# A change to a kernel

A Trainium2 kernel in raw Bass. Each change is traced through the code before it is run; then its result is given, and at the end why.

## The inputs

From the reference program:

~~~python
kernel_name = 'mk_gnn_resnorm_d2_gnn_r8_b22fe6'
~~~

The reference program's inputs, by name, type and shape:

~~~text
x: float32 [6250, 128]
src: int32 [200000]
dst: int32 [200000]
edge_attr_128: float32 [200000, 128]
L0_gnn_global_feats: float32 [256, 64]
L0_gnn_W: float32 [128, 320]
L1_gnn_W1: float32 [128, 128]
L1_gnn_b1: float32 [128]
L1_gnn_g1: float32 [128]
L1_gnn_bt1: float32 [128]
L1_gnn_We1: float32 [256, 128]
L1_gnn_be1: float32 [128]
L1_gnn_We2: float32 [128, 1]
L1_gnn_be2: float32 [1]
L1_gnn_Wn1: float32 [128, 128]
L1_gnn_bn1: float32 [128]
L1_gnn_Wn2: float32 [128, 1]
L1_gnn_bn2: float32 [1]
L1_gnn_Wg: float32 [256, 128]
L1_gnn_bg: float32 [128]
L1_gnn_g2: float32 [128]
L1_gnn_bt2: float32 [128]
~~~

## The kernel

This version passes the check below. Parts that the changes do not touch are left out, as marked.

~~~python
from contextlib import ExitStack
import concourse.bass as bass
from concourse import mybir
F32 = mybir.dt.float32
BF16 = mybir.dt.bfloat16
I32 = mybir.dt.int32
ALU = mybir.AluOpType
ACT = mybir.ActivationFunctionType
AX = mybir.AxisListType
DVE = mybir.EngineType.DVE
SP = mybir.EngineType.SP
P = 128
J = 4
CHUNK = P * J
W0 = 64
W = 40
PARTS = 3
WP = W * PARTS
WIN_ROWS = WP + 3
REGS = 16
LN_EPS = 1e-5
BANK = 512
def gnn_pair(nc, n_nodes, n_edges, io):
    n_chunks = -(-n_edges // CHUNK)
    last_start = n_edges - CHUNK
    repeated = (n_chunks * CHUNK - n_edges) // J
# ... lines 27 to 30 left out
    columns = padded + W0
    dst_rows = padded + -(-WIN_ROWS // PARTS)
    n_pairs = -(-n_chunks // 2)
    GB = 4
    n_groups = -(-n_blocks // GB)
    blocks_of = [min(GB, n_blocks - GB * g) for g in range(n_groups)]
# ... lines 37 to 43 stand in the diff
        def sb(name, shape, dt=F32):
            return ctx.enter_context(nc.sbuf_tensor(name, shape, dt))
# ... lines 46 to 51 stand in the diff
        gate_h = sums[:, 1, :]
        x_rows = sb("x_rows", [P, n_blocks, P])
        x_rows_flat = x_rows[:, :, :].rearrange("p b f -> p (b f)")
        x1_rows = sb("x1_rows", [P, n_blocks, P])
        h_cols = sb("h_cols", [P, padded])
        ring = sb("ring", [P, 21 * BANK])
        edge_ring = ring[:, 0:V_SLOTS * SUPER * J * P].rearrange("p (s c j f) -> p s c j f", s=V_SLOTS, c=SUPER, j=J)
# ... lines 59 to 66 left out
        chunk_dst = early_temp(row_groups * CHUNK).bitcast(I32).rearrange("p (g e) -> p g e", g=row_groups)
        starts = early_temp(row_groups * P)
# ... lines 69 to 75 left out
        lane_dst = sb("lane_dst", [P, n_chunks, J])
        extent = sb("extent", [P, row_groups, 2])
        widest = sb("widest", [1, 2])
        widest_i = sb("widest_i", [1, 1], I32)
        ident = sb("ident", [P, P])
        ident_b = sb("ident_b", [P, P], BF16)
        ones = sb("ones", [P, P])
        ones_b = sb("ones_b", [P, P], BF16)
# ... lines 84 to 89 stand in the diff
        w_edge = sb("w_edge", [P, P])
        w_glob = sb("w_glob", [64, P])
        glob_col = sb("glob_col", [64, 1])
        glob = sb("glob", [64, PARTS])
        w1 = sb("w1", [P, P])
        we1_src = sb("we1_src", [P, P])
# ... lines 96 to 101 left out
        bias_rest = early_temp(3 * P)[0:PARTS, :].rearrange("p (v f) -> p v f", v=3)
        bias_b = early_temp(PARTS * 3 * P // 2)[0:PARTS, :].bitcast(BF16).rearrange("p (k v f) -> p k v f", k=PARTS, v=3)
        bias_parts = sb("bias_parts", [PARTS, 3, P], BF16)
        inv_count = sb("inv_count", [P, n_blocks])
        wide = {n: sb(n + "_all", [P, P]) for n in ("g1", "bt1", "we2", "g2", "bt2")}
        behind = ring[:, V_SLOTS * SUPER * J * P:]
# ... lines 108 to 115 stand in the diff
        pad_rows = sb("pad_rows", [(dst_rows - padded) * PARTS, P], BF16)
        shift = sb("shift", [P, 1])
        far_dst = sb("far_dst", [P, J])
        far_src = sb("far_src", [P, J], I32)
        far_token = sb("far_token", [P, J], I32)
# ... lines 121 to 128 left out
        def temp(cols, dt=F32, depth=2):
            a = ring[:, at[0]:at[0] + cols * depth]
# ... lines 131 to 133 left out
        GC = GB * P
        pre = temp(GC)
        soft = temp(GC)
        y1 = temp(GC)
        x1_cols = temp(GC)
        z1 = temp(GC)
        rest = temp(GC)
# ... lines 141 to 144 left out
        END_SLOTS = SRC_SLOTS
        mix_rows = x_rows
        src_out = temp(2 * GC, depth=SRC_SLOTS)
        last_z = src_out[:, :, 0:GC]
        last_y = src_out[:, :, GC:2 * GC]
        dst_at = at[0]
# ... lines 151 to 160 stand in the diff
        bank = [ctx.enter_context(nc.psum_tensor(f"bank{i}", [P, BANK], F32)) for i in range(8)]
        const_bank = bank[7]
# ... lines 163 to 168 stand in the diff
                names[name] = sem("s_" + name)
            return names[name]
        def need(eng, name, n):
            if n >= 0:
                eng.wait_ge(done(name), n + 1)
        def loaded(eng, name, n=1):
            eng.wait_ge(done(name), 16 * n)
        def slot_uses(k, slots):
            return (n_groups - k + slots - 1) // slots
        def whole_blocks(g):
            return blocks_of[g] - (1 if g == n_groups - 1 and tail_nodes else 0)
        def out_dmas(k, end):
            return sum((whole_blocks(g) > 0) + (whole_blocks(g) < blocks_of[g]) for g in range(k, end, 2))
        def block_cols(g):
            return slice(g * GC, g * GC + blocks_of[g] * P)
        def chunk_start(c):
            return min(c * CHUNK, last_start)
        edge_rows = io["edge_attr_128"]
        def edges_of(c, n):
            s = chunk_start(c)
            return edge_rows[s:s + n * CHUNK, :].rearrange("(c p j) f -> p c (j f)", c=n, j=J)
# ... lines 190 to 194 left out
        slot_total = [0] * V_SLOTS
        super_ready = []
        for s in range(n_supers):
            slot_total[s % V_SLOTS] += 16 * len(super_loads(s))
            super_ready.append(slot_total[s % V_SLOTS])
        edge_in = [sem(f"s_edge_in{i}") for i in range(V_SLOTS)]
        gather_in = [sem(f"s_gather_in{i}") for i in range(G_SLOTS)]
        window_in = [sem(f"s_window_in{i}") for i in range(Q_SLOTS // Q_BATCH)]
        def window_batch(c):
            k = c // Q_BATCH
# ... lines 205 to 210 stand in the diff
                for out, v, hot in zip(outs, values, hots):
                    last = eng.matmul(out, hot[:, j, :], v[:, j, :], start=(j == 0), stop=(j == J - 1), skip_group_check=True)
            return last
        def edge_counts(eng, out, hots):
            half = hots.bitcast(BF16).rearrange("p c j (w t) -> p c j w t", t=2)
            for j in range(J):
                last = eng.matmul(out, ones_b[:, :], half[:, :, j, :, 1], start=(j == 0), stop=(j == J - 1), skip_group_check=True)
            return last
        def make_onehot(eng, out, dst, rows):
            return eng.tensor_tensor(out, iota1[:, :].unsqueeze(1).to_broadcast([P, rows, W0]),
                                     dst.unsqueeze(2).to_broadcast([P, rows, W0]), ALU.is_equal)
        def make_onehot3(eng, out, dst):
            return eng.tensor_tensor(out, iota3_p.unsqueeze(1).to_broadcast([P, J, WP]),
                                     dst.unsqueeze(2).to_broadcast([P, J, WP]), ALU.is_equal)
        def turn_onehot3(eng, out, hot):
            for j in range(J):
                last = eng.transpose(out[:, j, :], hot[:, j, :], ident_b[:, :])
            return last
        def dst_part(eng, out, hot_t, win):
            for j in range(J):
                last = eng.matmul(out[:, j, :], hot_t[:, j, :], win, start=True, stop=True, skip_group_check=True)
            return last
        def add_src_part(eng, out, rows_):
            return eng.tensor_tensor(out, out, rows_[:, :, 0:P], ALU.add)
        def edge_dots(eng, out, hid):
            for j in range(J):
                last = eng.scalar_tensor_tensor(hid[:, j, :], hid[:, j, :], 0.0, wide["we2"][:, :], ALU.max,
                                                ALU.mult, accum_out=out[:, j:j + 1])
            return last
        def weigh(eng, out, dst, wt):
            for j in range(J):
                last = eng.tensor_scalar(out[:, j, :], iota1_p, dst[:, j:j + 1], wt[:, j:j + 1], ALU.is_equal, ALU.mult)
            return last
        def weighted_sums(eng, out, rows_, hot):
            for j in range(J):
                last = eng.matmul(out, rows_[:, j, P:2 * P], hot[:, j, :], start=(j == 0), stop=(j == J - 1))
            return last
# ... lines 248 to 256 left out
        def further_windows(eng, layer, body):
            width = (W0, W)[layer]
            need(eng, "widest", 0)
            reach_all = eng.value_load(widest_i[0:1, 0:1], min_val=0, max_val=n_nodes - 1)
            with eng.If(reach_all > width - 1):
                count = eng.alloc_register(f"item{layer}")
                eng.reg_mov(count, 0)
                with eng.Fori(0, n_chunks) as c:
                    first = eng.value_load(start_row[0:1, bass.ds(c, 1)], min_val=0, max_val=n_nodes - 1)
                    end = eng.value_load(end_row[0:1, bass.ds(c, 1)], min_val=0, max_val=n_nodes)
                    with eng.If(first + width < end):
                        with eng.Fori(first + width, end, width) as start:
                            eng.reg_add(count, count, 1)
                            body(eng.snap(count, min_val=1, max_val=1 << 20), c, start,
# ... lines 271 to 282 stand in the diff
            return min(2, n_chunks - 2 * q) * W0
        def hot_slots(q):
            first = 2 * (q % HOT_PAIRS)
            return slice(first, first + min(2, n_chunks - 2 * q))
        def pair_bank(q):
            return bank[(2, 3, 6)[q % 3]]
        def pair_out(q):
            return pair_bank(q)[:, 0:4 * W0].rearrange("p (t k w) -> p t k w", t=2, k=2)
        block = ctx.enter_context(nc.Block())
        @block.sync
        def _(eng):
            for g in range(row_groups):
                n = min(P, n_chunks - g * P)
# ... lines 296 to 301 stand in the diff
                    k = c - s * SUPER
                    eng.dma_start(edge_ring[:, s % V_SLOTS, k:k + n, :, :].rearrange("p c j f -> p c (j f)"),
                                  edges_of(c, n)).then_inc(edge_in[s % V_SLOTS], 16)
            def far_edges(item, c, start, first):
                row = eng.value_load(edge_row[0:1, bass.ds(c, 1)], min_val=0, max_val=last_start // J)
# ... lines 307 to 312 left out
            def src_table_out(g):
# ... lines 314 to 316 left out
                eng.dma_start(src_table[g * GC:g * GC + nb * P, :].rearrange("(b p) f -> p b f", p=P),
                              src_out[:, g % SRC_SLOTS, 0:nb * 2 * P].rearrange("p (b f) -> p b f", b=nb)).then_inc(done(f"src_table{g % SRC_SLOTS}"), 16)
            def dst_table_out(g):
                nb = blocks_of[g]
                need(eng, "part2", g)
                eng.dma_start(dst_table[g * GC * PARTS:(g * GC + nb * P) * PARTS, :].rearrange("(b p s) f -> p b (s f)", p=P, s=PARTS),
                              dst_out[:, g % 2, 0:nb * PARTS * P].rearrange("p (b f) -> p b f", b=nb)).then_inc(done(f"dst_table{g % 2}"), 16)
            run_stages(n_groups, [(0, src_table_out), (DST_AT - NORM2_AT - 2, dst_table_out)])
# ... lines 325 to 335 stand in the diff
            def far_window(item, c, start, first):
                row = eng.snap(start * PARTS, min_val=0, max_val=PARTS * n_nodes)
                eng.wait_ge(done("far_acc2"), item)
                eng.dma_start(window[:, 0, :], dst_table[bass.ds(row, WIN_ROWS), :]).then_inc(done("far_window"), 16)
            need(eng, "hidden", n_chunks - 1)
            further_windows(eng, 1, far_window)
            for g in range(n_groups):
# ... lines 343 to 346 left out
                if full:
                    eng.dma_start(io["out"][g * GC:g * GC + full * P, :].rearrange("(b p) f -> p b f", p=P),
# ... lines 349 to 351 left out
            for k in range(2):
                loaded(eng, f"out{k}", out_dmas(k, n_groups))
        @block.gpsimd
        def _(eng):
            eng.memset(ident[:, :], 0.0).then_inc(done("blank"), 1)
            eng.memset(ident_b[:, :], 0.0).then_inc(done("blank"), 1)
            eng.memset(ones[:, :], 1.0)
# ... lines 359 to 362 left out
            eng.iota(iota_i[:, :], pattern=[[1, W], [0, PARTS]], base=0, channel_multiplier=0)
            eng.iota(iota1_i[:, :], pattern=[[1, W0]], base=0, channel_multiplier=0)
            eng.iota(edge_row[:, :], pattern=[[P, n_chunks]], base=0, channel_multiplier=0).then_inc(done("blank"), 1)
            need(eng, "blank", 2)
            for m in (ident, ident_b):
                last = eng.affine_select(out=m[:, :], in_=m[:, :], compare_op=ALU.not_equal, fill=1.0, base=0,
                                         pattern=[[-1, P]], channel_multiplier=1)
            last.then_inc(done("constants"), 1)
# ... lines 371 to 390 left out
            loaded(eng, "small", N_SMALL)
            loaded(eng, "x_rows", 2 if tail_nodes else 1)
            run_stages(n_groups, [(2, residual), (NORM2_AT, gain)])
            loaded(eng, "lane_src")
            for k in range(min(SRC_SLOTS, n_groups)):
                loaded(eng, f"src_table{k}", slot_uses(k, SRC_SLOTS))
            need(eng, "res", n_groups - 1)
            for c in range(n_chunks):
                need(eng, "wsum", c - G_SLOTS)
                if c == own_slots:
                    need(eng, "part2", n_groups - 1)
                for j in range(J):
                    t = c * J + j
                    eng.indirect_dma_start(gathered(c)[:, j, :], None, src_table,
                                           bass.IndirectOffsetOnAxis(ap=lane_src[:, t:t + 1], axis=0)).then_inc(gather_in[c % G_SLOTS], 16)
# ... lines 406 to 411 left out
            need(eng, "wsum", n_chunks - 1)
            further_windows(eng, 1, far_gather)
            need(eng, "acc2_all", 0)
            def apart(g):
                cols = block_cols(g)
                need(eng, "mix_mul", g - 2)
                eng.tensor_tensor(soft[:, g % 2, 0:blocks_of[g] * P], aggr[:, cols], h_cols[:, cols], ALU.subtract).then_inc(done("apart"), 1)
# ... lines 419 to 424 left out
            run_stages(n_groups, [(1, mix_mul), (0, apart)])
            for g in range(n_groups):
# ... lines 427 to 436 left out
        def _(eng):
            def load(dst, src):
                eng.dma_start(dst, src).then_inc(done("small"), 16)
            small = [
# ... lines 441 to 447 left out
                (be2_all[:, :], io["L1_gnn_be2"].rearrange("(a k) -> a k", a=1).partition_broadcast(P)),
                (bias[:, 0, :], io["L1_gnn_b1"].rearrange("(a k) -> a k", a=1).partition_broadcast(PARTS)),
                (bias[:, 1, :], io["L1_gnn_be1"].rearrange("(a k) -> a k", a=1).partition_broadcast(PARTS)),
                (wide["g1"][:, :], io["L1_gnn_g1"].rearrange("(a k) -> a k", a=1).partition_broadcast(P)),
                (wide["bt1"][:, :], io["L1_gnn_bt1"].rearrange("(a k) -> a k", a=1).partition_broadcast(P)),
                (wide["we2"][:, :], io["L1_gnn_We2"].rearrange("k a -> a k").partition_broadcast(P)),
                (wide["g2"][:, :], io["L1_gnn_g2"].rearrange("(a k) -> a k", a=1).partition_broadcast(P)),
                (wide["bt2"][:, :], io["L1_gnn_bt2"].rearrange("(a k) -> a k", a=1).partition_broadcast(P)),
            ]
            assert len(small) == N_SMALL
            for dst, src in small:
                load(dst, src)
# ... lines 460 to 465 stand in the diff
                eng.dma_start(lane_src[:, :], io["src_by_lane"]).then_inc(done("lane_src"), 16)
            eng.preload_act_table_set("natural_log_exp_and_others")
# ... lines 468 to 473 stand in the diff
                if q == max(n_pairs - LATE_PAIRS, 0):
                    late_loads()
                need(eng, "pair_mm", q)
                need(eng, "pair_turn", q - 2)
                r = pair_nodes(q)
                eng.activation(pair_rows[0:r, q % 2, :], bank[q % 2][0:r, 0:P], ACT.Copy).then_inc(done("pair_rows"), 1)
                if q and q % GROUP_EVERY == 0 and q // GROUP_EVERY <= n_groups:
                    xw_out(q // GROUP_EVERY - 1)
            for g in range(min((n_pairs - 1) // GROUP_EVERY, n_groups), n_groups):
                xw_out(g)
            def far_rows(item, c, start, first):
                eng.wait_ge(done("far_mm"), item)
                eng.activation(pair_rows[0:W0, 0, :], pair_sums_of(0), ACT.Copy).then_inc(done("far_rows"), 1)
# ... lines 487 to 508 left out
            def norm1_act(g):
                need(eng, "offset1", g)
                last = None
                for b in range(DVE_BLOCKS, blocks_of[g]):
                    last = eng.activation(x1_rows[:, g * GB + b, :], y1[:, g % 2, b * P:(b + 1) * P], ACT.Identity,
                                          bias=offset[:, g % 2, b:b + 1], scale=rstd[:, g % 2, b:b + 1])
                if last is None:
                    eng.sem_inc(done("norm1_act"), 1)
                else:
                    last.then_inc(done("norm1_act"), 1)
            def x1_turned(g):
# ... lines 520 to 522 left out
                eng.activation(x1_cols[:, g % 2, 0:n], bank[1][:, 0:n], ACT.Copy).then_inc(done("x1_cols"), 1)
            def relu(g):
                nb = blocks_of[g]
                need(eng, "offset", g)
                if g >= SRC_SLOTS:
                    loaded(eng, f"src_table{g % SRC_SLOTS}", g // SRC_SLOTS)
                o = src_out[:, g % SRC_SLOTS, 0:nb * 2 * P].rearrange("p (b f) -> p b f", b=nb)[:, :, P:2 * P]
                eng.activation(o, z1[:, g % 2, 0:nb * P].rearrange("p (b f) -> p b f", b=nb), ACT.Relu).then_inc(done("relu"), 1)
            def h_turned(g):
                n = blocks_of[g] * P
                need(eng, "h_turn", g)
                if g == 0:
                    need(eng, "xw_mm", n_groups - 1)
                eng.activation(h_cols[:, block_cols(g)], bank[3][:, 0:n], ACT.Copy).then_inc(done("h_cols"), 1)
            def src_rows(g):
                nb = blocks_of[g]
                need(eng, "src_mm", g)
                if g >= SRC_SLOTS:
                    loaded(eng, f"src_table{g % SRC_SLOTS}", g // SRC_SLOTS)
                o = src_out[:, g % SRC_SLOTS, 0:nb * 2 * P].rearrange("p (b f) -> p b f", b=nb)[:, :, 0:P]
                eng.activation(o, bank[4][:, 0:nb * P].rearrange("p (b f) -> p b f", b=nb), ACT.Copy).then_inc(done("src_rows"), 1)
            def part(g, k):
                return dst_out[:, g % 2, 0:blocks_of[g] * PARTS * P].rearrange("p (b s f) -> p b s f", s=PARTS, f=P)[:, :, k, :]
            def part0(g):
                nb = blocks_of[g]
                need(eng, "dst_mm", g)
                if g >= 2:
                    loaded(eng, f"dst_table{g % 2}", g // 2)
                eng.activation(part(g, 0), bank[5][:, 0:nb * P].rearrange("p (b f) -> p b f", b=nb), ACT.Copy).then_inc(done("part0"), 1)
            def part1(g):
                nb = blocks_of[g]
                need(eng, "rest", g)
                eng.activation(part(g, 1), rest[:, g % 2, 0:nb * P].rearrange("p (b f) -> p b f", b=nb), ACT.Copy).then_inc(done("part1"), 1)
            run_stages(n_groups, [
                (4, norm1_act), (NORM2_AT + 2, h_turned), (4, x1_turned), (1, softplus),
# ... lines 558 to 567 stand in the diff
                eng.activation(weight[:, c % 4, :], logit[:, c % 4, :], ACT.Sigmoid, bias=be2_all[:, 0:1]).then_inc(done("weight"), 1)
                if c % GROUP_EVERY == GROUP_EVERY // 2 and 0 < c // GROUP_EVERY <= n_groups:
                    gate_h_out(c // GROUP_EVERY - 1)
            def gate_h_out(g):
                need(eng, "gate_h_mm", g)
# ... lines 573 to 584 stand in the diff
            def gate(g):
                n = blocks_of[g] * P
                need(eng, "gate_logit", g)
                eng.activation(pre[:, g % 2, 0:n], pre[:, g % 2, 0:n], ACT.Sigmoid).then_inc(done("gate"), 1)
            def mix_out(g):
                nb = blocks_of[g]
                need(eng, "mix_turn", g)
                eng.activation(mix_rows[:, g * GB:g * GB + nb, :].rearrange("p b f -> p (b f)"), bank[2 + g % 2][:, 0:nb * P],
                               ACT.Copy).then_inc(done("mix_rows"), 1)
            run_stages(n_groups, [(0, gate), (3, mix_out)])
            eng.preload_act_table_set("natural_log_exp_and_others")
            need(eng, "moments3", n_groups - 1)
# ... lines 597 to 600 left out
            def out_norm(g):
                need(eng, "mix_rows", g)
                need(eng, "res2", g - END_SLOTS)
                for b in range(blocks_of[g]):
                    k = g * GB + b
                    last = eng.activation(last_z[:, g % END_SLOTS, b * P:(b + 1) * P], mix_rows[:, k, :], ACT.Identity,
                                          bias=offset_all[:, k:k + 1], scale=rstd_all[:, k:k + 1])
                last.then_inc(done("out_norm"), 1)
            run_stages(n_groups, [
                (2, lambda g: inverse_std(g, "moments4", rstd2, moments2, "rstd4", "out_rows")), (0, out_norm)])
        @block.tensor
        def _(eng):
            need(eng, "constants", 0)
            for g in range(row_groups):
                n = min(P, n_chunks - g * P)
                for k in range(2):
# ... lines 617 to 622 stand in the diff
                       skip_group_check=True).then_inc(done("glob_mm"), 1)
            def xw(g):
                nb = blocks_of[g]
                if g == 0:
                    loaded(eng, "x_cols")
                    need(eng, "bias_parts", 0)
                need(eng, "xw", g - 2)
                for b in range(nb):
                    o = bank[4 + g % 2][:, b * P:(b + 1) * P]
                    n0 = (g * GB + b) * P
                    eng.matmul(o, h_cols[:, n0:n0 + P], w_node[:, :], start=True, stop=False)
                    last = eng.matmul(o, ones_b[0:PARTS, :], bias_parts[:, 2, :], start=False, stop=True)
                last.then_inc(done("xw_mm"), 1)
            def pair_mm(q):
                chunks = range(2 * q, min(2 * q + 2, n_chunks))
                s = 2 * q // SUPER
                if 2 * q % SUPER == 0:
                    eng.wait_ge(edge_in[s % V_SLOTS], super_ready[s])
# ... lines 641 to 643 left out
                edge_sums(eng, [pair_sums_of(c) for c in chunks],
                          [edge_ring[:, s % V_SLOTS, c % SUPER, :, :] for c in chunks],
# ... lines 646 to 648 left out
            def pair_turn(q):
# ... lines 650 to 652 left out
                if q % GROUP_EVERY == GROUP_EVERY - 1 and q // GROUP_EVERY < n_groups:
                    xw(q // GROUP_EVERY)
            run_stages(n_pairs, [(0, pair_mm), (1, pair_turn)])
            for g in range(min(n_pairs // GROUP_EVERY, n_groups), n_groups):
# ... lines 657 to 667 left out
            def per_block(g, out, lhs, rhs, added=None, turn=False):
                for b in range(blocks_of[g]):
                    o = out[:, b * P:(b + 1) * P]
                    if turn:
                        last = eng.transpose(o, lhs(b), ident[:, :])
                    else:
                        last = eng.matmul(o, lhs(b), rhs, start=True, stop=added is None)
                        if added is not None:
                            last = eng.matmul(o, ones_b[0:PARTS, :], bias_parts[:, added, :], start=False, stop=True)
                return last
            def mean_mm(g):
                need(eng, "pre", g - 1)
                for b in range(g * GB, g * GB + blocks_of[g]):
                    last = eng.matmul(count_out[:, b:b + 1], sums[0:1, 1, b * P:(b + 1) * P], ones[0:1, 0:1],
                                      start=True, stop=True, skip_group_check=True)
                last.then_inc(done("count_mm"), 1)
                per_block(g, bank[0], lambda b: sums[:, 0, (g * GB + b) * P:(g * GB + b + 1) * P], w_edge[:, :]).then_inc(done("mean_mm"), 1)
            def x1_turn(g):
# ... lines 686 to 688 left out
                per_block(g, bank[1], lambda b: x1_rows[:, g * GB + b, :], None, turn=True).then_inc(done("x1_turn"), 1)
# ... lines 690 to 693 left out
            def h_turn(g):
                need(eng, "relu", g)
                need(eng, "h_cols", g - 1)
                per_block(g, bank[3], lambda b: src_out[:, g % SRC_SLOTS, b * 2 * P + P:(b + 1) * 2 * P], None, turn=True).then_inc(done("h_turn"), 1)
            def h_block(g, b):
                return h_cols[:, (g * GB + b) * P:(g * GB + b + 1) * P]
            def src_mm(g):
                need(eng, "h_cols", g)
                need(eng, "src_rows", g - 1)
                per_block(g, bank[4], lambda b: h_block(g, b), we1_src[:, :]).then_inc(done("src_mm"), 1)
            def dst_mm(g):
                need(eng, "rest", g - 1)
                per_block(g, bank[5], lambda b: h_block(g, b), we1_dst[:, :], added=1).then_inc(done("dst_mm"), 1)
            run_stages(n_groups, [
# ... lines 708 to 738 stand in the diff
                eng.wait_ge(done("far_weigh"), item)
                weighted_sums(eng, window_out(0), gathered(0), weighted[:, 0, :, :]).then_inc(done("far_wsum"), 1)
            further_windows(eng, 1, far)
            need(eng, "acc2_all", 0)
            def gate_mm(g):
                n = blocks_of[g] * P
                need(eng, "gate_logit", g - 2)
                eng.matmul(bank[g % 2][:, 0:n], wg_a[:, :], aggr[:, block_cols(g)], start=True, stop=True).then_inc(done("gate_mm"), 1)
            def mix_turn(g):
                need(eng, "mix", g)
                need(eng, "mix_rows", g - 2)
                per_block(g, bank[2 + g % 2], lambda b: aggr[:, (g * GB + b) * P:(g * GB + b + 1) * P], None, turn=True).then_inc(done("mix_turn"), 1)
            run_stages(n_groups, [(0, gate_mm), (3, mix_turn)])
        @block.vector
        def _(eng):
            own = done("dve")
            made = [0]
            def step(ins):
                made[0] += 1
                ins.then_inc(own, 1)
# ... lines 759 to 764 stand in the diff
            for g in range(row_groups):
                n = min(P, n_chunks - g * P)
                for k, op in enumerate((ALU.min, ALU.max)):
                    last = eng.tensor_reduce(extent[0:n, g, k:k + 1], chunk_dst[0:n, g, :], AX.X, op)
            last.then_inc(done("extent"), 1)
            need(eng, "extent", 0)
            need(eng, "constants", 0)
            for g in range(row_groups):
                n = min(P, n_chunks - g * P)
                for k in range(2):
                    if g:
                        eng.wait_ge(done("extent_mm"), 2 * (g - 1) + k + 1)
                    eng.tensor_scalar(diag[0:n, k, 0:n], ident[0:n, 0:n], extent[0:n, g, k:k + 1], None, ALU.mult).then_inc(done("diag"), 1)
            eng.wait_ge(done("extent_mm"), 2 * row_groups)
            low, high = bank[4][:, 0:n_chunks], bank[5][:, 0:n_chunks]
# ... lines 780 to 783 left out
            step(eng.tensor_tensor(reach[0:1, 0:n_chunks], high[0:1, :], starts[0:1, 0:n_chunks], ALU.subtract))
# ... lines 785 to 787 left out
            loaded(eng, "lane_dst_i")
            step(eng.tensor_copy(lane_dst[:, :, :], lane_dst_i[:, :, :]))
            step(eng.tensor_tensor(lane_dst[:, :, :], lane_dst[:, :, :],
                                   starts[:, 0:n_chunks].unsqueeze(2).to_broadcast([P, n_chunks, J]), ALU.subtract))
            if repeated:
                step(eng.memset(lane_dst[0:repeated, n_chunks - 1, :], -1.0))
            loaded(eng, "small", N_SMALL)
            eng.tensor_copy(glob[:, :], glob_col[:, 0:1].to_broadcast([64, PARTS])).then_inc(done("glob"), 1)
            need(eng, "glob_mm", 0)
            step(eng.tensor_copy(bias[:, 2, :], bank[4][0:PARTS, 0:P]))
            step(eng.tensor_copy(bias_b[:, 0, :, :], bias[:, :, :]))
            step(eng.tensor_tensor(bias_rest[:, :, :], bias[:, :, :], bias_b[:, 0, :, :], ALU.subtract))
            step(eng.tensor_copy(bias_b[:, 1, :, :], bias_rest[:, :, :]))
            step(eng.tensor_tensor(bias_b[:, 2, :, :], bias_rest[:, :, :], bias_b[:, 1, :, :], ALU.subtract))
            step(eng.tensor_scalar(bias_parts[:, :, :], bias_b[:, 0, :, :], ident[0:PARTS, 0:1], None, ALU.mult))
            for k in range(1, PARTS):
                step(eng.scalar_tensor_tensor(bias_parts[:, :, :], bias_b[:, k, :, :], ident[0:PARTS, k:k + 1],
                                              bias_parts[:, :, :], ALU.mult, ALU.add))
# ... lines 806 to 812 stand in the diff
                            lane_dst[:, 2 * q:end, :].rearrange("p c j -> p (c j)"), (end - 2 * q) * J).then_inc(done("hot"), 1)
            def acc(q):
                nonlocal regs
                need(eng, "pair_turn", q)
                for c in range(2 * q, min(2 * q + 2, n_chunks)):
# ... lines 818 to 820 left out
                    add_window(eng, sums[:, :, :], regs[c % REGS], W0, pair_out(q)[:, :, c % 2, :]).then_inc(done("acc"), 1)
            run_stages(n_pairs, [(0, hot), (3, acc)])
            def far_item(item, c, start, first, width, dst_out_):
# ... lines 824 to 828 left out
                eng.tensor_scalar(dst_out_, lane_dst[:, bass.ds(c, 1), :].rearrange("p a j -> p (a j)"), shift[:, 0:1], None, ALU.subtract)
                eng.drain()
            def far_sums(item, c, start, first):
                far_item(item, c, start, first, W0, far_dst[:, :])
                make_onehot(eng, onehot[:, 0, :, :], far_dst[:, :], J).then_inc(done("far_hot"), 1)
                eng.wait_ge(done("far_turn0"), item)
                add_window(eng, sums[:, :, :], start, W0, pair_out(0)[:, :, 0, :]).then_inc(done("far_acc"), 1)
# ... lines 836 to 840 left out
            def pre_(g):
# ... lines 842 to 848 left out
                for b in range(blocks_of[g]):
                    k = g * GB + b
                    last = eng.scalar_tensor_tensor(pre[:, g % 2, b * P:(b + 1) * P], bank[0][:, b * P:(b + 1) * P],
                                                    inv_count[:, k:k + 1], x1_rows[:, k, :], ALU.mult, ALU.add)
                last.then_inc(done("pre"), 1)
# ... lines 854 to 865 left out
            def bn_moments(g, y, st, out, name):
                nb = blocks_of[g]
                for b in range(nb):
                    last = eng.bn_stats(st[:, g % 2, b, :], y[:, b * P:(b + 1) * P])
                last.then_inc(done(name + "_stats"), 1)
                need(eng, name + "_stats", g)
                for b in range(nb):
                    last = eng.bn_aggr(out[:, b, :], st[:, g % 2, b, :])
                last.then_inc(done(name), 1)
# ... lines 875 to 877 left out
            def normalize(g, out, y, rs, mom, blocks=GB):
                for b in range(min(blocks, blocks_of[g])):
                    last = eng.tensor_scalar(out(b), y[:, b * P:(b + 1) * P], mom[:, g % 2, b, 0:1], rs[:, g % 2, b:b + 1], ALU.subtract, ALU.mult)
                return last
# ... lines 882 to 895 left out
            def rest_(g):
# ... lines 897 to 901 left out
                eng.tensor_tensor(r, bank[5][:, 0:nb * P].rearrange("p (b f) -> p b f", b=nb), three[:, :, 0, :], ALU.subtract).then_inc(done("rest"), 1)
            def part2(g):
# ... lines 904 to 907 left out
                eng.tensor_tensor(three[:, :, 2, :], r, three[:, :, 1, :], ALU.subtract).then_inc(done("part2"), 1)
            run_stages(n_groups, [
                (4, norm1), (1, pre_), (2, soft_sum), (3, moments1_), (NORM2_AT, norm2), (5, moments2_),
                (DST_AT + 1, rest_), (DST_AT + 2, part2)])
            need(eng, "mean_mm", n_groups - 1)
            step(eng.memset(aggr, 0.0))
            def x1_offset(g):
                nb = blocks_of[g]
# ... lines 916 to 926 stand in the diff
                add_src_part(eng, hidden(c), gathered(c)).then_inc(done("hidden_sum"), 1)
            def logits(c):
                need(eng, "hidden_sum", c)
                need(eng, "weight", c - 4)
                edge_dots(eng, logit[:, c % 4, :], hidden(c)).then_inc(done("logit"), 1)
            def weigh_(c):
                need(eng, "weight", c)
                need(eng, "wsum", c - 3)
                weigh(eng, weighted[:, c % 3, :, :], lane_dst[:, c, :], weight[:, c % 4, :]).then_inc(done("weigh"), 1)
            def acc2(c):
                nonlocal regs
                if c % REGS == 0:
                    regs = load_starts(start_row, c, DVE)
# ... lines 940 to 951 stand in the diff
                eng.wait_ge(done("far_gather"), item * (16 * J))
                add_src_part(eng, hidden(0), gathered(0))
                eng.drain()
                edge_dots(eng, logit[:, 0, :], hidden(0)).then_inc(done("far_logit"), 1)
                eng.wait_ge(done("far_weight"), item)
                weigh(eng, weighted[:, 0, :, :], far_dst[:, :], weight[:, 0, :]).then_inc(done("far_weigh"), 1)
                eng.wait_ge(done("far_wsum"), item)
                add_window(eng, aggr, start, W, window_out(0)).then_inc(done("far_acc2"), 1)
                eng.wait_ge(done("far_acc2"), item + 1)
            need(eng, "acc2", n_chunks - 1)
# ... lines 962 to 965 left out
            def gate_logit(g):
                n = blocks_of[g] * P
                need(eng, "gate_mm", g)
                need(eng, "gate_h", g)
                need(eng, "mix_mul", g - 2)
                eng.tensor_tensor(pre[:, g % 2, 0:n], bank[g % 2][:, 0:n], gate_h[:, block_cols(g)], ALU.add).then_inc(done("gate_logit"), 1)
# ... lines 972 to 979 left out
            run_stages(n_groups, [(0, gate_logit), (2, mix), (4, moments3)])
# ... lines 981 to 985 left out
            def out_rows(g):
                need(eng, "rstd4", g)
                if g >= 2:
                    loaded(eng, f"out{g % 2}", out_dmas(g % 2, g))
                normalize(g, lambda b: y1[:, g % 2, b * P:(b + 1) * P], last_y[:, g % END_SLOTS, :], rstd2, moments2).then_inc(done("out_rows"), 1)
# ... lines 991 to 996 stand in the diff
def run_stages(n, stages):
    for t in range(n + max(d for d, _ in stages)):
        for d, f in stages:
            if 0 <= t - d < n:
                f(t - d)
def kernel(**inputs):
# ... lines 1003 to 1007 left out
    def by_chunk(a):
        whole = (n_edges - 1) // CHUNK * CHUNK
        return np.concatenate([a[:whole], a[n_edges - CHUNK:]]).reshape(-1, CHUNK)
# ... lines 1011 to 1022 left out
    for name, a in arrays.items():
        io[name] = nc.dram_tensor("in_" + name, a.shape, mybir.dt.from_np(a.dtype), kind="ExternalInput").ap()
    io["out"] = nc.dram_tensor("out_rows", (n_nodes, P), F32, kind="ExternalOutput").ap()
# ... lines 1026 to 1028 left out
~~~

## The check

Each version is built for the chip and then run in the instruction-level simulator with its race detector on. The run must end, and the outputs must be finite and agree with the reference within bounds. A version can fail by a data race, a semaphore race, a deadlock, NaN or inf, wrong values, a read of memory that it has not written, or a refusal by the build. The simulator fills memory that was never written with NaN and refuses most reads of bytes that still belong to an earlier tile. The race detector takes semaphore waits and drains, with what follows from them, as order. Queue order serves between TensorE's matmuls and transposes, except in the row-tile case below; on another engine it does not order a compute instruction's write after an earlier compute instruction's read, whatever the distance. It also counts as data races, when nothing orders them, two engines on one PSUM bank and 32-partition quadrant, reads included; two matmuls from different row tiles of one tiling mode into one bank and quadrant; and two Pool instructions in which different Q7 cores both read or both write the same 16 partitions, the cores being counted from each operand's start partition. A wait on an engine's compute instruction covers its earlier compute instructions. Most reads of SBUF or PSUM bytes last written under another tensor's name are refused, padding included.

## Change 1, to the kernel above

~~~diff
--- before.py
+++ after.py
@@ -37,7 +37,8 @@
     row_groups = -(-n_chunks // P)
     SUPER = 2
     n_supers = -(-n_chunks // SUPER)
-    V_SLOTS, G_SLOTS, Q_SLOTS, Q_BATCH = 8, 15, 16, 4
+    V_SLOTS, G_SLOTS, Q_SLOTS, Q_BATCH = 8, 12, 16, 4
+    R_SLOTS, R_BATCH, T_SLOTS = 3, 4, 4
     SRC_SLOTS, HOT_PAIRS = 3, 3
     ctx = ExitStack()
     with ctx:
@@ -46,6 +47,7 @@
         def sem(name):
             return ctx.enter_context(nc.semaphore(name))
         src_table = nc.dram_tensor("src_table", (padded, 2 * P), F32).ap()
+        rel_table = nc.dram_tensor("rel_table", (n_chunks, CHUNK), BF16).ap()
         dst_table = nc.dram_tensor("dst_table", (dst_rows * PARTS, P), BF16).ap()
         sums = sb("sums", [P, 2, columns])
         aggr = sums[:, 0, :]
@@ -84,6 +86,7 @@
         iota_i = sb("iota_i", [P, WP], I32)
         iota1_i = sb("iota1_i", [P, W0], I32)
         iota1 = sb("iota1", [P, W0])
+        iota3_row = sb("iota3_row", [1, WP])
         eps = sb("eps", [P, 1])
         half = sb("half", [P, 1])
         w_node = sb("w_node", [P, P])
@@ -108,8 +111,9 @@
         hot_cols = 2 * HOT_PAIRS * J * W0
         onehot = behind[:, 0:hot_cols].rearrange("p (c j w) -> p c j w", c=2 * HOT_PAIRS, j=J)
         pair_rows = behind[:, hot_cols:hot_cols + 2 * P].rearrange("p (q f) -> p q f", q=2)
-        onehot3 = sb("onehot3", [P, 3, J, WP], BF16)
-        onehot3_t = sb("onehot3_t", [WP, 2, J, P], BF16)
+        far_onehot3 = sb("far_onehot3", [P, J, WP], BF16)
+        onehot3_t = sb("onehot3_t", [WP, T_SLOTS, J, P], BF16)
+        row_node = sb("row_node", [WP, 1])
         logit = sb("logit", [P, 4, J])
         weight = sb("weight", [P, 4, J])
         weighted = sb("weighted", [P, 3, J, W])
@@ -151,10 +155,12 @@
         dst_out = temp(GC * PARTS // 2, BF16)
         SLOT = J * 2 * P
         own_slots = min(G_SLOTS, n_blocks * P // SLOT)
-        ring_slots = list(range(0, 12 * GC, SLOT)) + list(range(12 * GC, dst_at, SLOT))
+        ring_slots = list(range(R_SLOTS * SLOT, 12 * GC, SLOT)) + list(range(12 * GC, dst_at, SLOT))
         gather_slots = [x_rows_flat[:, i * SLOT:(i + 1) * SLOT] for i in range(own_slots)] + \
             [ring[:, a:a + SLOT] for a in ring_slots]
         assert len(gather_slots) >= G_SLOTS
+        rel = ring[0:WP, 0:R_SLOTS * SLOT].bitcast(BF16).rearrange("w (s c e) -> w s c e", s=R_SLOTS, c=R_BATCH)
+        rel_out = x_rows_flat[:, 0:row_groups * CHUNK // 2].bitcast(BF16).rearrange("p (g e) -> p g e", g=row_groups)
         window = ring[0:WIN_ROWS, dst_at:dst_at + Q_SLOTS * P // 2].bitcast(BF16).rearrange("w (q f) -> w q f", q=Q_SLOTS)
         def gathered(c):
             return gather_slots[c % G_SLOTS].rearrange("p (j f) -> p j f", j=J)
@@ -163,6 +169,7 @@
         iota3_p = const_bank[:, 0:WP]
         iota1_p = const_bank[:, 128:128 + W]
         count_out = const_bank[:, 256:256 + n_blocks]
+        row_node_p = const_bank[0:WP, 500:501]
         names = {}
         def done(name):
             if name not in names:
@@ -205,6 +212,7 @@
             n = Q_SLOTS // Q_BATCH
             loads = sum(min(Q_BATCH, n_chunks - b * Q_BATCH) for b in range(k % n, k + 1, n))
             return window_in[k % n], 16 * loads
+        rel_in = [sem(f"s_rel_in{i}") for i in range(R_SLOTS)]
         GROUP_EVERY = 8
         def edge_sums(eng, outs, values, hots):
             for j in range(J):
@@ -271,12 +279,14 @@
                                  first)
         def w1_bank(g):
             return bank[2 + 4 * (g % 2)]
-        def turned(c):
-            return bank[c % 2][0:WP, 0:J * P // 2].bitcast(BF16).rearrange("w (j e) -> w j e", j=J)
+        far_turned = bank[1][0:WP, 0:J * P // 2].bitcast(BF16).rearrange("w (j e) -> w j e", j=J)
+        gate_h_chunks = GROUP_EVERY * (n_groups + 1)
+        hidden_bank = [(0, 1, 2)[c % 3] if c < gate_h_chunks else (0, 1, 2, 6)[(c - gate_h_chunks) % 4] for c in range(n_chunks)]
+        last_in_bank = [max([d for d in range(c) if hidden_bank[d] == hidden_bank[c]], default=-1) for c in range(n_chunks)]
         def hidden(c):
-            return bank[2 + c % 2][:, :].rearrange("p (j f) -> p j f", j=J)
+            return bank[hidden_bank[c]][:, :].rearrange("p (j f) -> p j f", j=J)
         def window_out(c):
-            return bank[4 + c % 2][:, 0:W]
+            return bank[3 + c % 3][:, 0:W]
         def pair_sums_of(c):
             return bank[c // 2 % 2][c % 2 * W0:(c % 2 + 1) * W0, 0:P]
         def pair_nodes(q):
@@ -296,6 +306,11 @@
                 eng.dma_start(chunk_dst[0:n, g, :], io["dst_by_chunk"][g * P:g * P + n, :]).then_inc(done("chunk_dst"), 16)
             eng.dma_start(lane_dst_i[:, :, :], io["dst_by_lane"]).then_inc(done("lane_dst_i"), 16)
             for s in range(n_supers):
+                if s == min(V_SLOTS, n_supers - 1):
+                    need(eng, "rel", 0)
+                    for g in range(row_groups):
+                        n = min(P, n_chunks - g * P)
+                        eng.dma_start(rel_table[g * P:g * P + n, :], rel_out[0:n, g, :]).then_inc(done("rel_table"), 16)
                 if s >= V_SLOTS:
                     need(eng, "pair_mm", (s - V_SLOTS + 1) * SUPER // 2 - 1)
                 for c, n in super_loads(s):
@@ -325,11 +340,17 @@
             need(eng, "pad_rows", 0)
             eng.dma_start(dst_table[padded * PARTS:dst_rows * PARTS, :], pad_rows[:, :]).then_inc(done("dst_table_pad"), 16)
             loaded(eng, "dst_table_pad")
+            loaded(eng, "rel_table", row_groups)
             for k in range(2):
                 loaded(eng, f"dst_table{k}", slot_uses(k, 2))
             for c in range(n_chunks):
                 if c % REGS == 0:
                     regs = load_starts(start3_row, c, SP)
+                if c % R_BATCH == 0:
+                    n = min(R_BATCH, n_chunks - c)
+                    need(eng, "hot_t", c - (R_SLOTS - 1) * R_BATCH - 1)
+                    eng.dma_start(rel[:, c // R_BATCH % R_SLOTS, 0:n, :].rearrange("w c e -> w (c e)"),
+                                  rel_table[c:c + n, :].rearrange("c e -> (c e)").partition_broadcast(WP)).then_inc(rel_in[c // R_BATCH % R_SLOTS], 16)
                 if c % Q_BATCH == 0:
                     need(eng, "hidden", c - Q_SLOTS + Q_BATCH - 1)
                 eng.dma_start(window[:, c % Q_SLOTS, :], dst_table[bass.ds(regs[c % REGS], WIN_ROWS), :]).then_inc(window_batch(c)[0], 16)
@@ -460,6 +481,7 @@
             need(eng, "zeroed", 0)
             eng.dma_start(h_cols[:, 0:n_nodes], io["x_t"]).then_inc(done("x_cols"), 16)
             def late_loads():
+                loaded(eng, "rel_table", row_groups)
                 eng.dma_start(x_rows[:, 0:full_blocks, :], io["x"][0:full_blocks * P, :].rearrange("(b p) f -> p b f", p=P)).then_inc(done("x_rows"), 16)
                 if tail_nodes:
                     eng.dma_start(x_rows[0:tail_nodes, full_blocks, :], io["x"][full_blocks * P:n_nodes, :]).then_inc(done("x_rows"), 16)
@@ -468,6 +490,8 @@
             def xw_out(g):
                 nb = blocks_of[g]
                 need(eng, "xw_mm", g)
+                if g == 0:
+                    need(eng, "rel", 0)
                 eng.activation(x1_rows[:, g * GB:g * GB + nb, :].rearrange("p b f -> p (b f)"),
                                bank[4 + g % 2][:, 0:nb * P], ACT.Copy).then_inc(done("xw"), 1)
             for q in range(n_pairs):
@@ -558,10 +582,6 @@
                 (3, lambda g: inverse_std(g, "moments1", rstd, moments, "rstd1", "norm1")),
                 (NORM2_AT + 3, src_rows), (DST_AT + 1, part0), (DST_AT + 2, part1), (NORM2_AT + 1, relu),
                 (5, lambda g: inverse_std(g, "moments2", rstd2, moments2, "rstd2", "norm2"))])
-            def hot_turned(c):
-                need(eng, "hot_turn", c)
-                need(eng, "hidden", c - 2)
-                eng.activation(onehot3_t[:, c % 2, :, :], turned(c), ACT.Copy).then_inc(done("hot_t"), 1)
             def edge_weight(c):
                 need(eng, "logit", c)
                 need(eng, "weigh", c - 4)
@@ -573,12 +593,12 @@
                 if g == 0:
                     need(eng, "count_mm", n_groups - 1)
                 eng.activation(gate_h[:, block_cols(g)], bank[6][:, 0:blocks_of[g] * P], ACT.Identity, bias=bg_col[:, 0:1]).then_inc(done("gate_h"), 1)
-            run_stages(n_chunks, [(1, hot_turned), (3, edge_weight)])
+            run_stages(n_chunks, [(0, edge_weight)])
             for g in range(min(max(n_chunks - 1 - GROUP_EVERY // 2, 0) // GROUP_EVERY, n_groups), n_groups):
                 gate_h_out(g)
             def far(item, c, start, first):
                 eng.wait_ge(done("far_turn"), item)
-                eng.activation(onehot3_t[:, 0, :, :], turned(0), ACT.Copy).then_inc(done("far_hot_t"), 1)
+                eng.activation(onehot3_t[:, 0, :, :], far_turned, ACT.Copy).then_inc(done("far_hot_t"), 1)
                 eng.wait_ge(done("far_logit"), item)
                 eng.activation(weight[:, 0, :], logit[:, 0, :], ACT.Sigmoid, bias=be2_all[:, 0:1]).then_inc(done("far_weight"), 1)
             further_windows(eng, 1, far)
@@ -617,6 +637,9 @@
                     need(eng, "diag", 2 * g + k)
                     eng.matmul(bank[4 + k][:, g * P:g * P + n], ones[0:n, :], diag[0:n, k, 0:n],
                                start=True, stop=True, skip_group_check=True).then_inc(done("extent_mm"), 1)
+            need(eng, "iota3", 0)
+            eng.matmul(row_node_p, iota3_row[0:1, :], ones[0:1, 0:1], start=True, stop=True,
+                       skip_group_check=True).then_inc(done("row_node_mm"), 1)
             loaded(eng, "small", N_SMALL)
             need(eng, "glob", 0)
             eng.matmul(bank[4][0:PARTS, 0:P], glob[:, :], w_glob[:, :], start=True, stop=True,
@@ -708,31 +731,29 @@
                 (4, x1_turn), (5, w1_mm), (0, mean_mm), (NORM2_AT + 2, src_mm), (NORM2_AT + 1, h_turn), (DST_AT, dst_mm)])
             need(eng, "rest", n_groups - 1)
             need(eng, "src_rows", n_groups - 1)
-            def hot_turn(c):
-                need(eng, "hot3", c)
-                need(eng, "hot_t", c - 2)
-                turn_onehot3(eng, turned(c), onehot3[:, c % 3, :, :]).then_inc(done("hot_turn"), 1)
             def hidden_mm(c):
                 need(eng, "hot_t", c)
-                need(eng, "logit", c - 2)
+                need(eng, "logit", last_in_bank[c])
+                if hidden_bank[c] == 6:
+                    need(eng, "gate_h", n_groups - 1)
                 if c % Q_BATCH == 0:
                     eng.wait_ge(*window_batch(c))
-                dst_part(eng, hidden(c), onehot3_t[:, c % 2, :, :], window[0:WP, c % Q_SLOTS, :]).then_inc(done("hidden"), 1)
+                dst_part(eng, hidden(c), onehot3_t[:, c % T_SLOTS, :, :], window[0:WP, c % Q_SLOTS, :]).then_inc(done("hidden"), 1)
             def wsum(c):
                 need(eng, "weigh", c)
-                need(eng, "acc2", c - 2)
+                need(eng, "acc2", c - 3)
                 weighted_sums(eng, window_out(c), gathered(c), weighted[:, c % 3, :, :]).then_inc(done("wsum"), 1)
                 if c % GROUP_EVERY == GROUP_EVERY - 1 and c // GROUP_EVERY < n_groups:
                     gate_h_mm(c // GROUP_EVERY)
             def gate_h_mm(g):
                 need(eng, "gate_h", g - 1)
                 eng.matmul(bank[6][:, 0:blocks_of[g] * P], wg_h[:, :], h_cols[:, block_cols(g)], start=True, stop=True).then_inc(done("gate_h_mm"), 1)
-            run_stages(n_chunks, [(0, hot_turn), (2, hidden_mm), (5, wsum)])
+            run_stages(n_chunks, [(1, hidden_mm), (6, wsum)])
             for g in range(min(n_chunks // GROUP_EVERY, n_groups), n_groups):
                 gate_h_mm(g)
             def far(item, c, start, first):
                 eng.wait_ge(done("far_hot3"), item)
-                turn_onehot3(eng, turned(0), onehot3[:, 0, :, :]).then_inc(done("far_turn"), 1)
+                turn_onehot3(eng, far_turned, far_onehot3[:, :, :]).then_inc(done("far_turn"), 1)
                 eng.wait_ge(done("far_hot_t"), item)
                 eng.wait_ge(done("far_window"), item * 16)
                 dst_part(eng, hidden(0), onehot3_t[:, 0, :, :], window[0:WP, 0, :]).then_inc(done("far_hidden"), 1)
@@ -759,6 +780,7 @@
                 eng.wait_ge(own, made[0])
             need(eng, "blank", 2)
             step(eng.tensor_copy(iota1[:, :], iota1_i[:, :]))
+            eng.tensor_copy(iota3_row[:, :], iota_i[0:1, :]).then_inc(done("iota3"), 1)
             eng.tensor_copy(iota3_p, iota_i[:, :])
             step(eng.tensor_copy(iota1_p, iota1_i[:, 0:W]))
             loaded(eng, "chunk_dst", row_groups)
@@ -806,7 +828,18 @@
             eng.sem_inc(done("bias_parts"), 1)
             need(eng, "zeroed", 0)
             regs = None
+            def relative_rows():
+                need(eng, "row_node_mm", 0)
+                eng.tensor_copy(row_node[:, :], row_node_p)
+                for g in range(row_groups):
+                    n = min(P, n_chunks - g * P)
+                    last = eng.tensor_scalar(rel_out[0:n, g, :].rearrange("c (j p) -> c j p", j=J),
+                                             chunk_dst[0:n, g, :].rearrange("c (p j) -> c j p", j=J),
+                                             extent[0:n, g, 0:1], None, ALU.subtract)
+                last.then_inc(done("rel"), 1)
             def hot(q):
+                if q == REL_AT:
+                    relative_rows()
                 need(eng, "pair_mm", q - HOT_PAIRS)
                 end = min(2 * q + 2, n_chunks)
                 make_onehot(eng, onehot[:, hot_slots(q), :, :].rearrange("p c j w -> p (c j) w"),
@@ -916,11 +949,15 @@
                 need(eng, "x1_turn", g)
                 x = x1_rows[:, g * GB:g * GB + nb, :]
                 eng.tensor_tensor(x, x, wide["bt2"][:, :].unsqueeze(1).to_broadcast([P, nb, P]), ALU.add).then_inc(done("x1_offset"), 1)
-            def hot3(c):
+            def hot_t(c):
                 if c % GROUP_EVERY == GROUP_EVERY - 1 and c // GROUP_EVERY < n_groups:
                     x1_offset(c // GROUP_EVERY)
-                need(eng, "hot_turn", c - 3)
-                make_onehot3(eng, onehot3[:, c % 3, :, :], lane_dst[:, c, :]).then_inc(done("hot3"), 1)
+                k = c // R_BATCH
+                if c % R_BATCH == 0:
+                    eng.wait_ge(rel_in[k % R_SLOTS], 16 * (k // R_SLOTS + 1))
+                need(eng, "hidden", c - T_SLOTS)
+                eng.tensor_scalar(onehot3_t[:, c % T_SLOTS, :, :].rearrange("w j e -> w (j e)"), rel[:, k % R_SLOTS, c % R_BATCH, :],
+                                  row_node[:, 0:1], None, ALU.is_equal).then_inc(done("hot_t"), 1)
             def src_part(c):
                 need(eng, "hidden", c)
                 eng.wait_ge(gather_in[c % G_SLOTS], 16 * J * (c // G_SLOTS + 1))
@@ -940,12 +977,12 @@
                 need(eng, "wsum", c)
                 need(eng, "acc2", c - 1)
                 add_window(eng, aggr, regs[c % REGS], W, window_out(c)).then_inc(done("acc2"), 1)
-            run_stages(n_chunks, [(0, hot3), (4, weigh_), (3, src_part), (3, logits), (6, acc2)])
+            run_stages(n_chunks, [(0, hot_t), (5, weigh_), (3, src_part), (3, logits), (8, acc2)])
             for g in range(min(n_chunks // GROUP_EVERY, n_groups), n_groups):
                 x1_offset(g)
             def far(item, c, start, first):
                 far_item(item, c, start, first, W, far_dst[:, :])
-                make_onehot3(eng, onehot3[:, 0, :, :], far_dst[:, :]).then_inc(done("far_hot3"), 1)
+                make_onehot3(eng, far_onehot3[:, :, :], far_dst[:, :]).then_inc(done("far_hot3"), 1)
                 eng.wait_ge(done("far_token"), item)
                 eng.tensor_copy(far_src[:, :], lane_src[:, bass.ds(c * J, J)]).then_inc(done("far_src"), 1)
                 eng.wait_ge(done("far_hidden"), item)
@@ -991,6 +1028,7 @@
             run_stages(n_groups, [(2, out_rows), (1, moments4)])
 N_SMALL = 18
 LATE_PAIRS = 10
+REL_AT = 2
 NORM2_AT = 6
 DST_AT = 10
 DVE_BLOCKS = 2
~~~

### Trace

1. Hunks in order.
- `G_SLOTS` 15→12; new `R_SLOTS, R_BATCH, T_SLOTS = 3, 4, 4`.
- New DRAM `rel_table`; new SBUF `iota3_row`, `far_onehot3`, `row_node`; `onehot3_t` gets 4 slots.
- `ring_slots` starts at `R_SLOTS * SLOT`; `rel` views `ring`, `rel_out` views `x_rows_flat`.
- `row_node_p` is column 500 of bank 7; semaphores `rel_in`.
- `far_turned` in bank 1; `hidden` over banks 0,1,2(,6); `window_out` over banks 3,4,5.
- Sync: stores to `rel_table`, broadcast loads into `rel`.
- Scalar: waits on `rel_table` and `rel`; `hot_turned` removed; `far` uses `far_turned`.
- Tensor: `row_node_p` matmul; `hot_turn` removed; new waits and delays.
- Vector: `iota3_row` copy, `relative_rows`, `hot_t` replacing `hot3`, new delays; `REL_AT = 2`.

2. Bank 7 at the start. Vector order:
- `eng.tensor_copy(iota3_row...)` increments `iota3`.
- Next comes `eng.tensor_copy(iota3_p, iota_i[:, :])`, then `step(eng.tensor_copy(iota1_p, ...))`; both write bank 7.

Can the `row_node_p` matmul, waiting only on `iota3`, overlap those writes? It follows the extent loop on TensorE, which holds `need(eng, "diag", 2 * g + k)`. `diag` is incremented by VectorE after both copies, and a wait on an engine's compute instruction covers its earlier compute instructions. That wait orders the pair.

The later readers of bank 7 come after `need(eng, "row_node_mm", 0)` in `relative_rows`. The `count_out` matmuls come later on TensorE; their ordering against the vector read rests on lines left out. `hot` increments after the read do reach TensorE in the edge loop (lines 641 to 643, left out).

3. Values of `row_node`. With K=1 and M=120, `out[w] = iota3_row[0, w] * 1`. The pattern `[[1, W], [0, PARTS]]` gives w // 3, and `ones` is covered by `constants`. The `row_node` write is covered by the `rel` increment, which reaches `hot_t` through sync and `rel_in`. Shapes [120,1] agree.

4. `relative_rows` operands.
- `chunk_dst` (I32, SBUF) is read minus `extent[0:n, g, 0:1]`, written as bf16 into `rel_out`.
- Output index (j p) matches the `[w, j, e]` layout of `onehot3_t`; input index (p j) matches `edges_of`.
- Integers up to 256 are exact in bf16. Larger ones round to values far above 39 and never match.
- Repeated edges of the last chunk now match a row, but `weigh` still uses `lane_dst = -1`, so their weight column is zero.
- Whether `starts` equals `extent[..., 0]` unclamped is decided in lines 780 to 783, left out.

5. Who else owns the bytes of `chunk_dst`? `early_temp` is defined in lines 59 to 66, left out. The new `if g == 0: need(eng, "rel", 0)` stands before `xw_out` writes `x1_rows`, so a placement in `x1_rows` is guarded. `rel_out` sits in `x_rows` and is read by the store. The `x_rows` load waits on `loaded(eng, "rel_table", row_groups)`, the full count.

6. Deadlock around `rel`.
- Sync waits for `rel` at s = 8, after issuing supers 0..7.
- With `run_stages(n_pairs, [(0, hot), (3, acc)])`, `hot(2)` runs at t = 2, before any `acc`. It needs only `row_node_mm` and `pair_mm` −1, which is skipped.
- `row_node_mm` precedes `loaded(eng, "small", ...)` on TensorE and needs only `constants`, `iota3` and `diag`.

No cycle forms.

7. `rel` slots.
- `SLOT` = 4·256 = 1024 fp32 columns = 2048 bf16 = 4·512, so one batch fills one slot.
- Sync at c = 12 reuses slot 0 and waits `need(eng, "hot_t", 12 − 8 − 1 = 3)`, the last reader of batch 0. At c = 16 it waits for index 7.
- The vector wait for k = 3 is `rel_in[0] >= 32`, the second load on that semaphore, and each slot has one load in flight.
- First fill: ring columns 0..3071 are `pre` (0..1023), `soft` (..2047) and `y1` (..3071). Sync has waited for all `dst_table` stores, which follow `part2` of the last group. That lies downstream of `dst_mm`, `h_cols`, `relu` and so of the norm stages that read `pre`, `soft` and `y1`.
- The later reuse of `pre` and `soft` follows `acc2_all`, which comes after every `hot_t`.

8. Gather slots. From 3072 to 6144 there are 3 slots. If `rest` ends at 6144 and lines 141 to 144 add nothing, `src_out` adds 3072 more, which is 3 slots. The old total of 9 plus `own_slots` had to reach 15; the new 6 plus `own_slots` must reach 12, the same demand. With `G_SLOTS` = 12, gather c waits for `wsum(c − 12)`, while `src_part(c)` at vector t = c+3 only needs `wsum` from t = c−6. There is slack.

9. Pipeline cycles.
- TensorE at t runs `hidden_mm(t−1)` and `wsum(t−6)`.
- VectorE at t runs `hot_t(t)`, `weigh_(t−5)`, `src_part(t−3)`, `logits(t−3)`, `acc2(t−8)`.
- Below `gate_h_chunks`, `hidden_mm(c)` needs `logit(c−3)` from vector t = c, whose needs are `hidden(c−4)`, `hidden(c−3)`, `wsum(c−8)` (twice) and `weight(c−5)`, all earlier.
- `wsum(c)` at tensor t = c+6 needs `weigh(c)` and `acc2(c−3)`, both from vector t = c+5. That tick needs `hidden(c+2)` at tensor c+3 and `wsum(c−3)` at tensor c+3.
- ScalarE `gate_h_out(0)` at c = 12 needs `wsum(7)` at tensor t = 13. `weight(13)` is first needed at vector t = 18.

All these waits point backwards.

10. Bank 6. `gate_h_chunks` = 8(n_groups+1), and bank 6 is first used at c = 8n+11. It waits for `gate_h(n−1)`, issued at scalar c = 8n+4, after `gate_h_mm(n−1)` at tensor t = 8n+5, long before t = 8n+12. Reuse is covered by `last_in_bank`, including the switch from period 3 to period 4. The first `gate_h_mm` against earlier `w1_bank` readers of bank 6 is ordered through `rest` of the last group.

11. First use of banks 0..5 in the chunk phase. TensorE waits for `rest` and `src_rows` of the last group. Bank 3's reader `h_turned` is covered by `src_mm`'s `need(eng, "h_cols", g)`. The readers of banks 0, 1 and 2 precede `rest` or `src_rows` on their engines. `window_out(c)` in bank 3 + c%3 is freed by `acc2(c−3)`, which matches the wait.

12. Removed blocks.
- `hot_turned` carried `need hidden c−2`, now `need(eng, "hidden", c - T_SLOTS)` on VectorE.
- Its wait on `hot_turn` and the `hot3` waits have no object left.
- After the loop, `gate_mm` writes banks 0 and 1 behind `acc2_all`.

13. Far path. `far_turned` in bank 1 is written after `far_hot3`, a vector increment that follows all `logits`. ScalarE's write of `onehot3_t[:, 0]` follows `far_turn`, and so the vector writes and earlier matmuls. `hidden(0)` is bank 0 and `window_out(0)` is bank 3, both distinct from bank 1.

14. Legality and space.
- The `is_equal` has a bf16 SBUF input, an fp32 pointer scalar and a bf16 output, all starting at partition 0.
- The DMAs are bf16 to bf16, with no cast on the sync queue.
- SBUF change in bytes: −2880 + 960 (`far_onehot3`) + 2048 (`onehot3_t`) + 480 + 4 = about +612. The total cannot be formed from the printed lines.

15. Weighing. No printed line yields a certain fault. Open points are the placement of `chunk_dst`, the relation of `starts` to `extent`, and about 0.6 KiB of growth. The riskiest new access is the late read of `chunk_dst` together with the borrowing of `x_rows` for `rel_out`. These are closed by `need(eng, "rel", 0)` in `xw_out` and by `loaded(eng, "rel_table", row_groups)` in `late_loads`. The forecast is a pass.

Verdict before the run: it passes the check (chance of passing: 66 in 100).

### Result

The version passed the check. It also gave the right result on a Trainium2 chip.

## Why change 1 passed

A near version failed with a data race:

~~~text
PsumBankConflict: PSUM bank conflict (core 0): DVE READ(bank4) and the earlier PE WRITE(bank4) both use PSUM bank 4, partitions 0-31, and nothing orders them: the earlier instruction is PE instruction #3137 and engine DVE is only synchronized with PE instructions through #3121.
Prior Instruction I-16173 :  PE Matmult out=[dt.float32@bank4_set+64:[[512, 128], [1, 40]]] in=[dt.float32@weighted_set+440:[[480, 128], [1, 40]], dt.float32@x_rows_set+2944:[[6272, 128], [1, 128]]] start_tensor_calc=False stop_tensor_calc=True tile_size=(128, 128) tile_position=(0, 0)  update:S[s_wsum]++1
[cut]
~~~

From that version to this one:

~~~diff
--- before.py
+++ after.py
@@ -281,8 +281,11 @@
             return bank[2 + 4 * (g % 2)]
         far_turned = bank[1][0:WP, 0:J * P // 2].bitcast(BF16).rearrange("w (j e) -> w j e", j=J)
+        gate_h_chunks = GROUP_EVERY * (n_groups + 1)
+        hidden_bank = [(0, 1, 2)[c % 3] if c < gate_h_chunks else (0, 1, 2, 6)[(c - gate_h_chunks) % 4] for c in range(n_chunks)]
+        last_in_bank = [max([d for d in range(c) if hidden_bank[d] == hidden_bank[c]], default=-1) for c in range(n_chunks)]
         def hidden(c):
-            return bank[c % 4][:, :].rearrange("p (j f) -> p j f", j=J)
+            return bank[hidden_bank[c]][:, :].rearrange("p (j f) -> p j f", j=J)
         def window_out(c):
-            return bank[4 + c % 2][:, c // 2 % 2 * W0:c // 2 % 2 * W0 + W]
+            return bank[3 + c % 3][:, 0:W]
         def pair_sums_of(c):
             return bank[c // 2 % 2][c % 2 * W0:(c % 2 + 1) * W0, 0:P]
@@ -731,5 +734,7 @@
             def hidden_mm(c):
                 need(eng, "hot_t", c)
-                need(eng, "logit", c - 4)
+                need(eng, "logit", last_in_bank[c])
+                if hidden_bank[c] == 6:
+                    need(eng, "gate_h", n_groups - 1)
                 if c % Q_BATCH == 0:
                     eng.wait_ge(*window_batch(c))
@@ -737,5 +742,5 @@
             def wsum(c):
                 need(eng, "weigh", c)
-                need(eng, "acc2", c - 4)
+                need(eng, "acc2", c - 3)
                 weighted_sums(eng, window_out(c), gathered(c), weighted[:, c % 3, :, :]).then_inc(done("wsum"), 1)
                 if c % GROUP_EVERY == GROUP_EVERY - 1 and c // GROUP_EVERY < n_groups:
~~~

The tightest place is the PSUM layout of the chunk phase. The rule comes from the check, and the Trainium skill ("PSUM — Partial Sum Buffer") agrees: two engines on one bank and quadrant collide even at different columns, so a guard must cover the bank.

The near version had `window_out(c) = bank[4 + c % 2][:, c // 2 % 2 * W0:...]` with `need(eng, "acc2", c - 4)`. Chunks c and c−2 shared a bank at columns 0 and 64, and the wait freed only the columns. The message shows a PE write at `bank4_set+64`, 40 wide, incrementing `s_wsum`: a `wsum(c)` with c % 4 = 2. The message is cut before it names the reader, but the only printed DVE read of bank 4 left unordered against `wsum(c)` is `acc2(c − 2)`, which waits only for `wsum(c − 2)`. TensorE instructions #3121 and #3137 are 16 apart, which fits two ticks of 4 + 4 matmuls.

Here `window_out(c) = bank[3 + c % 3][:, 0:W]` gives each window in flight its own bank. `need(eng, "acc2", c - 3)` names the last reader of that bank, and `acc2(c)` waits for `wsum(c)`, its last writer. The passing kernel held the same way, with two banks and `c - 2`. Bank 3 leaves `hidden`, whose reuse is ordered by `need(eng, "logit", last_in_bank[c])`, and bank 6 by the `gate_h` wait.

The trace in hindsight. Steps 10 and 11 decided it by matching bank period to wait; step 15 ranked `chunk_dst` riskiest instead. Step 9: "`wsum(c−8)` (twice) and `weight(c−5)`" omits `weight(c−7)` from `logits(c−3)`; the omitted wait also points backwards. Step 14: "about +612" recounts to 612, the 480 bytes of `iota3_row` included. Steps 2, 4, 5 and 8 rested on left-out lines, and step 7's column layout on `temp`. The pass settles, for these inputs, the `chunk_dst` placement, `starts` against `extent`, the gather slot count and the space.

To carry over. When a change deepens a pipeline whose PSUM outputs TensorE writes and another engine reads, check that each write waits for the last reader of the whole bank and quadrant, not of its own columns: the wait distance must not exceed the period of the bank index.
